# DLRM forward pass with three CIN layers and top MLP

A Trainium2 kernel in raw Bass, and a series of changes to it. Each change is traced through the code, then its result is given.

The kernel handles eight tiles of 128 rows, each as 16 groups of 8 rows; `tiles` writes out the first and last tile and loops over the six between. Pool gathers embeddings and adds partial sums, while SP loads weights and copies the transposed embeddings `x_f` into `x_same` and `x_shift`. PE makes the transposes and the matmuls of the CIN layers and the top MLP, taking the float32 operands of the first two layers as high and low parts that ACT and DVE make. ACT and DVE empty the PSUM banks, form the pairwise products and scale layer 1's chunks by `x_now`. Counted semaphores order everything: `wait` turns a tile number and an offset into a threshold, and layer 2 and the MLP of one tile run during the first groups of the next, or after the loop for the last tile.

## The inputs

The reference program's inputs, by name, type and shape:

~~~text
dense_ctx: float32 [1024, 16]
ids: int32 [1024, 39]
tbl_0: float32 [1250, 16]
tbl_1: float32 [12500, 16]
tbl_2: float32 [12500, 16]
tbl_3: float32 [125000, 16]
tbl_4: float32 [1000, 16]
tbl_5: float32 [1000, 16]
tbl_6: float32 [12500, 16]
tbl_7: float32 [12500, 16]
tbl_8: float32 [125000, 16]
tbl_9: float32 [1000, 16]
tbl_10: float32 [1250, 16]
tbl_11: float32 [1000, 16]
tbl_12: float32 [1000, 16]
tbl_13: float32 [1250, 16]
tbl_14: float32 [125000, 16]
tbl_15: float32 [1250, 16]
tbl_16: float32 [125000, 16]
tbl_17: float32 [1000, 16]
tbl_18: float32 [1000, 16]
tbl_19: float32 [125000, 16]
tbl_20: float32 [12500, 16]
tbl_21: float32 [125000, 16]
tbl_22: float32 [12500, 16]
tbl_23: float32 [12500, 16]
tbl_24: float32 [1250, 16]
tbl_25: float32 [1250, 16]
tbl_26: float32 [12500, 16]
tbl_27: float32 [125000, 16]
tbl_28: float32 [1000, 16]
tbl_29: float32 [125000, 16]
tbl_30: float32 [1250, 16]
tbl_31: float32 [1250, 16]
tbl_32: float32 [125000, 16]
tbl_33: float32 [1250, 16]
tbl_34: float32 [1250, 16]
tbl_35: float32 [12500, 16]
tbl_36: float32 [125000, 16]
tbl_37: float32 [12500, 16]
tbl_38: float32 [12500, 16]
W_top1: float32 [400, 512]
b_top1: float32 [512]
W_top2: float32 [512, 256]
b_top2: float32 [256]
W_top3: float32 [256, 1]
L0_rec_W0: float32 [128, 1521]
L0_rec_b0: float32 [128]
L0_rec_W1: float32 [128, 4992]
L0_rec_b1: float32 [128]
L0_rec_W2: float32 [128, 4992]
L0_rec_b2: float32 [128]
~~~

## The kernel

This version passes the check below.

~~~python
from contextlib import ExitStack
import concourse.bass as bass
from concourse import mybir
P = 128
B, F, D, H = 1024, 39, 16, 128
TILES = B // P
GB = P // D
GPT = P // GB
SHIFTS = (F + 1) // 2
WRAP = F + SHIFTS - 1
SPK = P // F
KR = SPK * F
KT = -(-SHIFTS // SPK)
KLAST = (SHIFTS - (KT - 1) * SPK) * F
QG = 4
QUARTERS = GPT // QG
QC = QG * P
LAYOUTS = SHIFTS + SPK
NDENSE, N1, N2 = 16, 512, 256
FJ = F + 1
JC = 4
CHUNKS = -(-F // JC)
DVE_CHUNKS = [1, 3, 5, 7]
ACT_CHUNKS = [0, 2, 4, 6, 8, 9]
DC, AC = len(DVE_CHUNKS), len(ACT_CHUNKS)
ACT_BANKS = 3
SLOTS = 4
STEPS = DC * JC
POOL_STEPS = AC - 1
PARTS = 2 + JC
PAIR = 2
PPT = GPT // PAIR
ZLEAD, XLEAD = 4, 3
L0_PLACES = [(0, 1), (0, 3), (0, 6), (0, 8), (0, 9), (1, 1), (1, 3)]
EARLY = 21
GATHER_PLACES = [1, 3, 5]
XT = 6
F32 = mybir.dt.float32
F32R = mybir.dt.float32r
I32 = mybir.dt.int32
ALU = mybir.AluOpType
ACT = mybir.ActivationFunctionType
AX_X = mybir.AxisListType.X
def wait(eng, sem, t, per_tile, n):
    if isinstance(t, int) and t * per_tile + n <= 0:
        return
    eng.wait_ge(sem, t * per_tile + n)
def chunk_j(c):
    return range(JC * c, min(JC * c + JC, F))
def dlrm_cin_kernel(nc, tables, ids, dense_t, w0a, w0b, b0, w1_t, b1, w2_t, b2,
                    wt1, bt1, wt2, bt2, wt3, identity, row_mask, out):
    ctx = ExitStack()
    with ctx:
        def sb(name, shape, dt=F32):
            return ctx.enter_context(nc.sbuf_tensor(name, shape, dt))
        def pb(name):
            return ctx.enter_context(nc.psum_tensor(name, [P, 512], F32))
        def sem(name):
            return ctx.enter_context(nc.semaphore(name))
        w1_hi = sb("w1_hi", [P, F * H], F32R)
        w1_lo = sb("w1_lo", [P, F * H], F32R)
        w2 = sb("w2", [P, F, H])
        w0_hi = sb("w0_hi", [KR, KT, H], F32R)
        w0_lo = sb("w0_lo", [KR, KT, H], F32R)
        wt1_z = sb("wt1_z", [P, 3, N1])
        wt1_dense = sb("wt1_dense", [NDENSE, N1])
        wt2_sb = sb("wt2_sb", [P, N1 // P, N2])
        wt3_sb = sb("wt3_sb", [P, N2 // P])
        bt1_sb = sb("bt1_sb", [P, N1 // P])
        bt2_sb = sb("bt2_sb", [P, N2 // P])
        b0_sb = sb("b0_sb", [P, 1])
        b0_16 = sb("b0_16", [P, 1])
        b1_rows = sb("b1_rows", [P, H])
        b2_sb = sb("b2_sb", [P, 1])
        b2_16 = sb("b2_16", [P, 1])
        ident = sb("ident", [P, P])
        mask = sb("mask", [P, GB])
        dense = sb("dense", [NDENSE, B])
        ids_tile = sb("ids_tile", [P, F], I32)
        emb = sb("emb", [P, WRAP * D])
        x_f = sb("x_f", [P, P, D])
        x_bd = sb("x_bd", [P, GPT, F])
        x_now = sb("x_now", [P, 4, FJ])
        x_same = sb("x_same", [P, 2, QC])
        x_shift = sb("x_shift", [P, 2, KT, QC])
        z = sb("z", [P, KT, P])
        z_hi = sb("z_hi", [P, 2, KT, PAIR * P], F32R)
        z_lo = sb("z_lo", [P, 2, KT, PAIR * P], F32R)
        x1_hi = sb("x1_hi", [P, 4 * P], F32R)
        x1_lo = sb("x1_lo", [P, 4 * P], F32R)
        scaled = sb("scaled", [P, SLOTS, JC * H])
        w0_two = scaled[0:KR, :, :].rearrange("p s n -> p (s n)")[:, 0:2 * KT * H].rearrange(
            "p (a k h) -> p a k h", a=2, k=KT)
        parts = sb("parts", [P, 2, PARTS, H])
        x2 = sb("x2", [P, 2, H])
        x_diag = sb("x_diag", [P, 2, GB, FJ])
        g_sb = sb("g_sb", [P, FJ, P])
        w1_raw = g_sb[:, 0:F, :].rearrange("k j h -> k (j h)")
        res0 = sb("res0", [P, P])
        z_top = sb("z_top", [P, 3, P])
        h1 = sb("h1", [P, N1 // P, P])
        h2 = sb("h2", [P, N2 // P, P])
        y_sb = x_f[64:65, 0:P // D, :].rearrange("p b d -> p (b d)")
        y_act = [pb(f"y_act{n}") for n in range(ACT_BANKS)]
        y_dve = [pb("y_dve0"), pb("y_dve1")]
        cin0 = pb("cin0")[:, 0:PAIR * P]
        g_ps = pb("g_ps")
        misc = pb("misc")
        s_ids = sem("ids_loaded")
        s_gather = sem("gathered")
        s_w1 = sem("w1_loaded")
        s_w0 = sem("w0_loaded")
        s_w2 = sem("w2_loaded")
        s_const = sem("consts_loaded")
        s_top = sem("top_loaded")
        s_ones = sem("ones_set")
        s_w1hi = sem("w1_hi_made")
        s_w1lo = sem("w1_lo_made")
        s_w0sum = sem("w0_summed")
        s_w0hi = sem("w0_hi_made")
        s_w0lo = sem("w0_lo_made")
        s_zhi = sem("z_hi_made")
        s_zlo = sem("z_lo_made")
        s_bias = sem("biases_made")
        s_xt = sem("x_transposed")
        s_xf = sem("x_f_written")
        s_xbd = sem("x_bd_written")
        s_z = sem("z_made")
        s_now = sem("x_now_made")
        s_wrap = sem("emb_wrapped")
        s_lay = [sem("x_laid_out_even"), sem("x_laid_out_odd")]
        s_cin0 = sem("cin0_summed")
        s_x1hi = sem("x1_hi_made")
        s_x1lo = sem("x1_lo_made")
        s_res0 = sem("res0_made")
        s_yact = sem("y_for_act")
        s_ydve = sem("y_for_dve")
        s_scaled = sem("scaled")
        s_steps = sem("dve_steps")
        s_pool = sem("pool_steps")
        s_x2 = sem("x2_made")
        s_diag = sem("x_diag_made")
        s_g = sem("g_summed")
        s_gc = sem("g_written")
        s_cin2 = sem("cin2_summed")
        s_ztop0 = sem("z_top0_made")
        s_ztop1 = sem("z_top1_made")
        s_ztop2 = sem("z_top2_made")
        s_h1p = sem("h1_summed")
        s_h1 = sem("h1_made")
        s_h2p = sem("h2_summed")
        s_h2 = sem("h2_made")
        s_yp = sem("y_summed")
        s_y = sem("y_made")
        s_out = sem("y_stored")
        block = ctx.enter_context(nc.Block())
        def tiles(eng, body):
            body(0, True, False)
            with eng.Fori(1, TILES - 1) as t:
                body(t, False, False)
            body(TILES - 1, False, True)
        @block.sync
        def _(sp):
            def load_ids(t, row=None):
                wait(sp, s_gather, t, 16 * F, 0)
                sp.dma_start(ids_tile[:, :], ids[bass.ds(t * P if row is None else row, P), :]).then_inc(s_ids, 16)
            load_ids(0)
            sp.dma_start(ident[:, :], identity).then_inc(s_const, 16)
            sp.dma_start(mask[:, :], row_mask).then_inc(s_const, 16)
            sp.dma_start(b0_sb[:, :], b0).then_inc(s_const, 16)
            sp.dma_start(b2_sb[:, :], b2).then_inc(s_const, 16)
            sp.dma_start(b1_rows[:, :], bass.AP(b1.tensor, 0, [[0, P], [1, H]])).then_inc(s_const, 16)
            sp.dma_start(w0_two[:, 0], w0a).then_inc(s_w0, 16)
            sp.dma_start(w0_two[:, 1], w0b).then_inc(s_w0, 16)
            sp.dma_start(w1_raw, w1_t).then_inc(s_w1, 16)
            sp.dma_start(w2[:, :, :], w2_t).then_inc(s_w2, 16)
            sp.dma_start(wt1_z[:, :, :], wt1[0:3 * H, :].rearrange("(l p) n -> p l n", p=P)).then_inc(s_top, 16)
            sp.dma_start(wt1_dense[:, :], wt1[3 * H:3 * H + NDENSE, :]).then_inc(s_top, 16)
            sp.dma_start(wt2_sb[:, :, :], wt2.rearrange("(l p) n -> p l n", p=P)).then_inc(s_top, 16)
            sp.dma_start(wt3_sb[:, :], wt3).then_inc(s_top, 16)
            sp.dma_start(bt1_sb[:, :], bt1).then_inc(s_top, 16)
            sp.dma_start(bt2_sb[:, :], bt2).then_inc(s_top, 16)
            sp.dma_start(dense[:, :], dense_t).then_inc(s_top, 16)
            def lay_out(t, q):
                wait(sp, s_z, t, GPT, QG * (q - 1))
                if q == 0:
                    wait(sp, s_xf, t, 4, 4)
                cols = x_f[:, :, :].rearrange("f b d -> f (b d)")[:, q * QC:(q + 1) * QC]
                for k in range(SPK):
                    sp.dma_start(x_same[k * F:(k + 1) * F, q % 2, :], cols[0:F, :]).then_inc(s_lay[q % 2], 16)
                for s in range(SHIFTS):
                    row = s % SPK * F
                    sp.dma_start(x_shift[row:row + F, q % 2, s // SPK, :], cols[s:s + F, :]).then_inc(s_lay[q % 2], 16)
            def store(t, row=None):
                wait(sp, s_y, t, 1, 1)
                sp.dma_start(out[:, bass.ds(t * P if row is None else row, P)], y_sb).then_inc(s_out, 16)
            def body(t, first, last):
                ids_row = out_row = None
                if not first and not last:
                    ids_row, out_row = sp.snap((t + 2) * P), sp.snap((t - 1) * P)
                lay_out(t, 2)
                if not first:
                    store(t - 1, out_row)
                lay_out(t, 3)
                if not last:
                    load_ids(t + 2, ids_row)
                    lay_out(t + 1, 0)
                    lay_out(t + 1, 1)
            load_ids(1)
            sp.wait_ge(s_ones, 2)
            lay_out(0, 0)
            lay_out(0, 1)
            tiles(sp, body)
            store(TILES - 1)
            sp.wait_ge(s_out, 16 * TILES)
        @block.gpsimd
        def _(pool):
            def gather(t, fields):
                for f in fields:
                    nc.gpsimd.indirect_dma_start(
                        out=emb[:, f * D:(f + 1) * D], out_offset=None, in_=tables[f],
                        in_offset=bass.IndirectOffsetOnAxis(ap=ids_tile[:, f:f + 1], axis=0),
                    ).then_inc(s_gather, 16)
            def gather_waits(t):
                wait(pool, s_ids, t, 16, 16)
                wait(pool, s_xt, t, XT, -2)
            def add(t, n, out_, a, b):
                wait(pool, s_pool, t, GPT * POOL_STEPS, n)
                nc.gpsimd.tensor_tensor(out_, a, b, ALU.add).then_inc(s_pool, 1)
            def body(t, first, last):
                for i in range(GPT):
                    total = parts[:, i % 2, 2:PARTS, :].rearrange("p s h -> p (s h)")
                    if i == GPT - EARLY // 3 and not last:
                        gather_waits(t + 2)
                    wait(pool, s_x2, t, GPT, i - 1)
                    for m in range(1, AC):
                        wait(pool, s_scaled, t, GPT * AC, AC * i + m + 1)
                        n = len(chunk_j(ACT_CHUNKS[m])) * H
                        slot = (AC * i + m) % SLOTS
                        add(t, POOL_STEPS * i + m - 1, total[:, 0:n],
                            scaled[:, (slot - 1) % SLOTS, :] if m == 1 else total[:, 0:n], scaled[:, slot, 0:n])
                        if m in GATHER_PLACES and not last:
                            n = GATHER_PLACES.index(m)
                            if i < (F - EARLY) // 3:
                                gather(t + 1, [EARLY + 3 * i + n])
                            if i >= GPT - EARLY // 3:
                                gather(t + 2, [3 * (i - GPT + EARLY // 3) + n])
            gather_waits(0)
            gather(0, range(F))
            gather_waits(1)
            gather(1, range(EARLY))
            tiles(pool, body)
        @block.scalar
        def _(act):
            def x_f_copy(t, a):
                wait(act, s_xt, t, XT, a + 1)
                if a == 0:
                    for odd in range(2):
                        wait(act, s_lay[odd], t, 16 * LAYOUTS * QUARTERS // 2, 0)
                nc.scalar.copy(x_f[0:WRAP, :, 4 * a:4 * a + 4].rearrange("f b d -> f d b"),
                               misc[0:WRAP, 0:4 * P].rearrange("f (d b) -> f d b", d=4)).then_inc(s_xf, 1)
            def z_high(t, i):
                wait(act, s_cin0, t, PPT, i // PAIR - 1)
                wait(act, s_z, t, GPT, i + 1)
                c = i % PAIR * P
                nc.scalar.copy(z_hi[0:KR, i // PAIR % 2, :, c:c + P], z[0:KR, :, :]).then_inc(s_zhi, 1)
            def x1_high(t, pair):
                wait(act, s_yact, t, GPT * AC, PAIR * AC * (pair - 1))
                wait(act, s_cin0, t, PPT, pair + 1)
                c = pair % 2 * PAIR * P
                nc.scalar.activation(x1_hi[:, c:c + PAIR * P], cin0, ACT.Identity, bias=b0_sb[:, 0:1]).then_inc(s_x1hi, 1)
            def g_copy(t, i):
                wait(act, s_g, t, GPT, i + 1)
                if i == 0:
                    wait(act, s_cin2, t, 1, 0)
                    wait(act, s_ztop1, t, 1, 0)
                nc.scalar.copy(g_sb[:, :, GB * i:GB * i + GB].rearrange("k j b -> k b j"),
                               g_ps[:, 0:GB * FJ].rearrange("k (b j) -> k b j", b=GB)).then_inc(s_gc, 1)
            def scale(t, i, m):
                c = ACT_CHUNKS[m]
                slot = (AC * i + m) % SLOTS
                wait(act, s_yact, t, GPT * AC, AC * i + m + 1)
                q = AC * i + m - SLOTS
                n = POOL_STEPS * (q // AC) + max(q % AC - 1, 0) + 1
                wait(act, s_pool, t, GPT * POOL_STEPS, n)
                for k, j in enumerate(chunk_j(c)):
                    ins = nc.scalar.activation(scaled[:, slot, k * H:(k + 1) * H],
                                               y_act[(AC * i + m) % ACT_BANKS][:, k * H:(k + 1) * H], ACT.Copy,
                                               scale=x_now[:, i % 4, j:j + 1])
                ins.then_inc(s_scaled, 1)
            def res1_copy(t):
                wait(act, s_gc, t, GPT, GPT)
                wait(act, s_h1p, t, 1, 0)
                nc.scalar.copy(z_top[:, 1, :], g_sb[:, F, :]).then_inc(s_ztop1, 1)
            def res2_copy(t):
                wait(act, s_cin2, t, 1, 1)
                nc.scalar.activation(z_top[:, 2, :], misc[:, 0:P], ACT.Identity, bias=b2_16[:, 0:1]).then_inc(s_ztop2, 1)
            def relu1(t):
                wait(act, s_h1p, t, 1, 1)
                wait(act, s_h2p, t, 1, 0)
                for m in range(N1 // P):
                    ins = nc.scalar.activation(h1[:, m, :], misc[:, m * P:(m + 1) * P], ACT.Relu, bias=bt1_sb[:, m:m + 1])
                ins.then_inc(s_h1, 1)
            def relu2(t):
                wait(act, s_h2p, t, 1, 1)
                wait(act, s_yp, t, 1, 0)
                for m in range(N2 // P):
                    ins = nc.scalar.activation(h2[:, m, :], misc[:, m * P:(m + 1) * P], ACT.Relu, bias=bt2_sb[:, m:m + 1])
                ins.then_inc(s_h2, 1)
            def y_copy(t):
                wait(act, s_yp, t, 1, 1)
                wait(act, s_out, t, 16, 0)
                nc.scalar.copy(y_sb, misc[0:1, 0:P]).then_inc(s_y, 1)
            def body(t, first, last):
                for i in range(GPT):
                    wait(act, s_now, t, GPT, i + 1)
                    scale(t, i, 0)
                    scale(t, i, 1)
                    if not (last and i + ZLEAD >= GPT):
                        z_high(t, i + ZLEAD)
                    scale(t, i, 2)
                    if not last and i in (7, 8):
                        x_f_copy(t + 1, 2 * (i - 7))
                    if i % PAIR == PAIR - 1 and not (last and i + 1 >= GPT):
                        x1_high(t, (i + 1) // PAIR)
                    scale(t, i, 3)
                    scale(t, i, 4)
                    scale(t, i, 5)
                    if not first:
                        if i == 1:
                            res1_copy(t - 1)
                            res2_copy(t - 1)
                        if i == 2:
                            relu1(t - 1)
                        if i == 3:
                            relu2(t - 1)
                        if i == 4:
                            y_copy(t - 1)
                    if i > 0:
                        g_copy(t, i - 1)
                    elif not first:
                        g_copy(t - 1, GPT - 1)
                    if not last and i in (7, 8):
                        x_f_copy(t + 1, 2 * (i - 7) + 1)
            act.wait_ge(s_w0sum, 1)
            nc.scalar.copy(w0_hi[:, :, :], w0_two[:, 0]).then_inc(s_w0hi, 1)
            act.wait_ge(s_w1, 16)
            nc.scalar.copy(w1_hi[:, :], w1_raw).then_inc(s_w1hi, 1)
            for a in range(4):
                x_f_copy(0, a)
            act.wait_ge(s_const, 80)
            for i in range(ZLEAD):
                z_high(0, i)
            x1_high(0, 0)
            act.wait_ge(s_top, 16 * 7)
            act.wait_ge(s_bias, 2)
            act.wait_ge(s_w1lo, 1)
            act.wait_ge(s_w0lo, 1)
            tiles(act, body)
            g_copy(TILES - 1, GPT - 1)
            res1_copy(TILES - 1)
            res2_copy(TILES - 1)
            relu1(TILES - 1)
            relu2(TILES - 1)
            y_copy(TILES - 1)
        @block.vector
        def _(dve):
            def x_bd_copy(t, half):
                wait(dve, s_xt, t, XT, 5 + half)
                g0 = half * GPT // 2
                wait(dve, s_now, t, GPT, g0 - GPT // 2)
                src = misc[:, 0:GPT // 2 * F].rearrange("p (g f) -> p g f", f=F)
                nc.vector.tensor_copy(x_bd[:, g0:g0 + GPT // 2, :], src).then_inc(s_xbd, 1)
            def wrap(t):
                wait(dve, s_gather, t, 16 * F, 16 * F)
                wait(dve, s_xt, t, XT, -2)
                nc.vector.tensor_copy(emb[:, F * D:WRAP * D], emb[:, 0:(WRAP - F) * D]).then_inc(s_wrap, 1)
            def products(t, i):
                q = i // QG
                wait(dve, s_lay[q % 2], t, 16 * LAYOUTS * QUARTERS // 2, 16 * LAYOUTS * (q // 2 + 1))
                wait(dve, s_zhi, t, GPT, i)
                wait(dve, s_zlo, t, GPT, i)
                cols = slice(i % QG * P, (i % QG + 1) * P)
                nc.vector.tensor_tensor(z[0:KR, :, :], x_same[0:KR, q % 2, cols].unsqueeze(1).broadcast_to([KR, KT, P]),
                                        x_shift[0:KR, q % 2, :, cols], ALU.mult).then_inc(s_z, 1)
            def z_low(t, i):
                wait(dve, s_cin0, t, PPT, i // PAIR - 1)
                wait(dve, s_zhi, t, GPT, i + 1)
                pair, c = i // PAIR % 2, i % PAIR * P
                nc.vector.tensor_tensor(z_lo[0:KR, pair, :, c:c + P], z[0:KR, :, :],
                                        z_hi[0:KR, pair, :, c:c + P].bitcast(F32), ALU.subtract).then_inc(s_zlo, 1)
            def x_now_copy(t, i):
                g = i % GPT
                wait(dve, s_xbd, t, 2, 2 * (i // GPT) + (1 if g < GPT // 2 else 2))
                wait(dve, s_scaled, t, GPT * AC, AC * (i - 3))
                wait(dve, s_steps, t, GPT * STEPS, STEPS * (i - 3))
                wait(dve, s_diag, t, GPT, i - 3)
                nc.vector.tensor_copy(x_now[:, i % 4, 0:F], x_bd[:, g, 0:F]).then_inc(s_now, 1)
            def res0_sum(t, pair):
                if pair % PPT == 0:
                    wait(dve, s_ztop0, t, 1, pair // PPT)
                wait(dve, s_x1hi, t, PPT, pair + 1)
                b = pair % PPT * PAIR * GB
                nc.vector.tensor_reduce(res0[:, b:b + PAIR * GB], cin0.rearrange("h (b d) -> h b d", d=D),
                                        AX_X, ALU.add).then_inc(s_res0, 1)
            def x1_low(t, pair):
                wait(dve, s_x1hi, t, PPT, pair + 1)
                wait(dve, s_yact, t, GPT * AC, PAIR * AC * (pair - 1))
                c = pair % 2 * PAIR * P
                nc.vector.scalar_tensor_tensor(out=x1_lo[:, c:c + PAIR * P], in0=cin0, scalar=b0_sb[:, 0:1],
                                               in1=x1_hi[:, c:c + PAIR * P].bitcast(F32), op0=ALU.add,
                                               op1=ALU.subtract).then_inc(s_x1lo, 1)
            def multiply_add(t, i, m):
                wait(dve, s_ydve, t, GPT * DC, DC * i + m + 1)
                bank = y_dve[(DC * i + m) % 2]
                for k, j in enumerate(chunk_j(DVE_CHUNKS[m])):
                    n = JC * m + k
                    acc = parts[:, i % 2, n % 2, :]
                    y = bank[:, k * H:(k + 1) * H]
                    x = x_now[:, i % 4, j:j + 1]
                    wait(dve, s_steps, t, GPT * STEPS, STEPS * i + n - 1)
                    if n == 0:
                        wait(dve, s_x2, t, GPT, i - 1)
                    if n == 1:
                        ins = nc.vector.tensor_scalar(acc, y, x, None, ALU.mult)
                    else:
                        ins = nc.vector.scalar_tensor_tensor(out=acc, in0=y, scalar=x,
                                                             in1=b1_rows[:, :] if n == 0 else acc,
                                                             op0=ALU.mult, op1=ALU.add)
                    ins.then_inc(s_steps, 1)
            def x2_sum(t, i):
                wait(dve, s_pool, t, GPT * POOL_STEPS, POOL_STEPS * (i + 1))
                wait(dve, s_steps, t, GPT * STEPS, STEPS * (i + 1))
                wait(dve, s_g, t, GPT, i - 1)
                nc.vector.tensor_reduce(x2[:, i % 2, :], parts[:, i % 2, :, :].rearrange("p s h -> p h s"), AX_X,
                                        ALU.add).then_inc(s_x2, 1)
            def x_diagonal(t, i):
                wait(dve, s_g, t, GPT, i - 1)
                nc.vector.tensor_tensor(x_diag[:, i % 2, :, :], mask[:, :].unsqueeze(2).broadcast_to([P, GB, FJ]),
                                        x_now[:, i % 4, :].unsqueeze(1).broadcast_to([P, GB, FJ]),
                                        ALU.mult).then_inc(s_diag, 1)
            def body(t, first, last):
                for i in range(GPT):
                    wait(dve, s_now, t, GPT, i + 1)
                    multiply_add(t, i, 0)
                    if not (last and i + ZLEAD >= GPT):
                        products(t, i + ZLEAD)
                    multiply_add(t, i, 1)
                    if i > 0:
                        x2_sum(t, i - 1)
                    elif not first:
                        x2_sum(t - 1, GPT - 1)
                    if not (last and i + ZLEAD >= GPT):
                        z_low(t, i + ZLEAD)
                    multiply_add(t, i, 2)
                    if i == GPT - 1:
                        wait(dve, s_res0, t, PPT, PPT)
                        wait(dve, s_h1p, t, 1, 0)
                        nc.vector.tensor_scalar(z_top[:, 0, :], res0[:, :], b0_16[:, 0:1], None,
                                                ALU.add).then_inc(s_ztop0, 1)
                    if i % PAIR == PAIR - 1 and not (last and i + 1 >= GPT):
                        x1_low(t, (i + 1) // PAIR)
                        res0_sum(t, (i + 1) // PAIR)
                    x_diagonal(t, i)
                    multiply_add(t, i, 3)
                    if not (last and i + XLEAD >= GPT):
                        x_now_copy(t, i + XLEAD)
                    if not last and i in (11, 13):
                        x_bd_copy(t + 1, int(i == 13))
                    if not last and i == 6:
                        wrap(t + 1)
            nc.vector.memset(x_now[:, :, F:FJ], 1.0).then_inc(s_ones, 1)
            nc.vector.memset(x_shift[:, :, KT - 1, :], 0.0).then_inc(s_ones, 1)
            dve.wait_ge(s_const, 80)
            nc.vector.tensor_scalar(b0_16[:, :], b0_sb[:, :], float(D), None, ALU.mult).then_inc(s_bias, 1)
            nc.vector.tensor_scalar(b2_16[:, :], b2_sb[:, :], float(D), None, ALU.mult).then_inc(s_bias, 1)
            dve.wait_ge(s_w0, 32)
            nc.vector.tensor_tensor(w0_two[:, 0], w0_two[:, 0], w0_two[:, 1], ALU.add).then_inc(s_w0sum, 1)
            dve.wait_ge(s_w0hi, 1)
            nc.vector.tensor_tensor(w0_lo[:, :, :], w0_two[:, 0], w0_hi[:, :, :].bitcast(F32),
                                    ALU.subtract).then_inc(s_w0lo, 1)
            dve.wait_ge(s_w1hi, 1)
            nc.vector.tensor_tensor(w1_lo[:, :], w1_raw, w1_hi[:, :].bitcast(F32),
                                    ALU.subtract).then_inc(s_w1lo, 1)
            wrap(0)
            x_bd_copy(0, 0)
            x_bd_copy(0, 1)
            for i in range(ZLEAD):
                products(0, i)
                z_low(0, i)
            for i in range(XLEAD):
                x_now_copy(0, i)
            res0_sum(0, 0)
            x1_low(0, 0)
            dve.wait_ge(s_bias, 2)
            dve.wait_ge(s_ones, 2)
            tiles(dve, body)
            x2_sum(TILES - 1, GPT - 1)
        @block.tensor
        def _(pe):
            def x_one_waits(t, a):
                if a == 0:
                    wait(pe, s_gather, t, 16 * F, 16 * F)
                    wait(pe, s_wrap, t, 1, 1)
                    wait(pe, s_y, t, 1, -1)
                    wait(pe, s_xbd, t, 2, 0)
                else:
                    wait(pe, s_xf, t, 4, a)
            def x_two_waits(t, half):
                wait(pe, s_xf, t, 4, 4)
                if half == 1:
                    wait(pe, s_xbd, t, 2, 1)
            def x_stage_one(t, a):
                for k in range(4):
                    d = 4 * a + k
                    ins = nc.tensor.transpose(misc[0:WRAP, k * P:(k + 1) * P],
                                              emb[:, :].rearrange("p (f d) -> p f d", d=D)[:, :, d], ident[:, :])
                ins.then_inc(s_xt, 1)
            def x_stage_two(t, half):
                for k in range(GPT // 2):
                    g = half * GPT // 2 + k
                    ins = nc.tensor.transpose(misc[:, k * F:(k + 1) * F], x_f[0:F, GB * g:GB * g + GB, :],
                                              ident[0:F, 0:F])
                ins.then_inc(s_xt, 1)
            def layer0(t, pair, k):
                if k == 0:
                    wait(pe, s_zlo, t, GPT, PAIR * pair + PAIR)
                    wait(pe, s_x1lo, t, PPT, pair)
                    wait(pe, s_res0, t, PPT, pair)
                rows = KR if k < KT - 1 else KLAST
                for n, (w, x) in enumerate(((w0_hi, z_hi), (w0_lo, z_hi), (w0_hi, z_lo))):
                    ins = nc.tensor.matmul(cin0, w[0:rows, k, :], x[0:rows, pair % 2, k, :],
                                           start=(k == 0 and n == 0), stop=(k == KT - 1 and n == 2))
                if k == KT - 1:
                    ins.then_inc(s_cin0, 1)
            def layer1_chunk(t, i, c):
                if c == 0:
                    wait(pe, s_x1lo, t, PPT, i // PAIR + 1)
                if c in ACT_CHUNKS:
                    n = AC * i + ACT_CHUNKS.index(c)
                    bank, ready = y_act[n % ACT_BANKS], s_yact
                    wait(pe, s_scaled, t, GPT * AC, n + 1 - ACT_BANKS)
                else:
                    n = DC * i + DVE_CHUNKS.index(c)
                    bank, ready = y_dve[n % 2], s_ydve
                    wait(pe, s_steps, t, GPT * STEPS, JC * (n - 1))
                lo, hi = JC * c * H, min(JC * c + JC, F) * H
                for p, (x, w) in enumerate(((x1_hi, w1_hi), (x1_hi, w1_lo), (x1_lo, w1_hi))):
                    ins = nc.tensor.matmul(bank[:, 0:hi - lo], x[:, i % 4 * P:(i % 4 + 1) * P], w[:, lo:hi], start=(p == 0), stop=(p == 2))
                ins.then_inc(ready, 1)
            def g_matmul(t, i):
                wait(pe, s_x2, t, GPT, i + 1)
                wait(pe, s_gc, t, GPT, i)
                nc.tensor.matmul(g_ps[:, 0:GB * FJ], x2[:, i % 2, :], x_diag[:, i % 2, :, :],
                                 start=True, stop=True).then_inc(s_g, 1)
            def layer2(t, js, last=False):
                for j in js:
                    if j == 0:
                        wait(pe, s_gc, t, GPT, GPT)
                        wait(pe, s_y, t, 1, 0)
                        wait(pe, s_xbd, t, 2, 2 if last else 4)
                    ins = nc.tensor.matmul(misc[:, 0:P], w2[:, j, :], g_sb[:, j, :], start=(j == 0), stop=(j == F - 1))
                    if j == F - 1:
                        ins.then_inc(s_cin2, 1)
            def top1(t, m):
                if m == 0:
                    wait(pe, s_ztop0, t, 1, 1)
                    wait(pe, s_ztop1, t, 1, 1)
                    wait(pe, s_ztop2, t, 1, 1)
                for k in range(3):
                    nc.tensor.matmul(misc[:, m * P:(m + 1) * P], wt1_z[:, k, m * P:(m + 1) * P], z_top[:, k, :],
                                     start=(k == 0), stop=False)
                ins = nc.tensor.matmul(misc[:, m * P:(m + 1) * P], wt1_dense[:, m * P:(m + 1) * P],
                                       dense[:, bass.ds(t * P, P)], start=False, stop=True)
                if m == N1 // P - 1:
                    ins.then_inc(s_h1p, 1)
            def top2(t, m):
                wait(pe, s_h1, t, 1, 1)
                for k in range(N1 // P):
                    ins = nc.tensor.matmul(misc[:, m * P:(m + 1) * P], wt2_sb[:, k, m * P:(m + 1) * P], h1[:, k, :],
                                           start=(k == 0), stop=(k == N1 // P - 1))
                if m == N2 // P - 1:
                    ins.then_inc(s_h2p, 1)
            def top3(t):
                wait(pe, s_h2, t, 1, 1)
                for k in range(N2 // P):
                    ins = nc.tensor.matmul(misc[0:1, 0:P], wt3_sb[:, k:k + 1], h2[:, k, :],
                                           start=(k == 0), stop=(k == N2 // P - 1))
                ins.then_inc(s_yp, 1)
            def body(t, first, last):
                for i in range(GPT):
                    for c in range(CHUNKS):
                        if not last and i in (7, 8) and c in (3, 7):
                            x_one_waits(t + 1, 2 * (i - 7) + (c == 7))
                        if not last and i in (11, 13) and c == 6:
                            x_two_waits(t + 1, int(i == 13))
                        layer1_chunk(t, i, c)
                        if (i % PAIR, c) in L0_PLACES and not (last and i + PAIR >= GPT):
                            layer0(t, i // PAIR + 1, L0_PLACES.index((i % PAIR, c)))
                        if c == 7:
                            if i > 0:
                                g_matmul(t, i - 1)
                            elif not first:
                                g_matmul(t - 1, GPT - 1)
                        if not first:
                            if i == 0 and c == 9:
                                layer2(t - 1, range(0, 4))
                            if i == 1 and c <= 6:
                                layer2(t - 1, range(4 + 5 * c, 9 + 5 * c))
                            if i == 2 and c in (4, 5, 6, 8):
                                top1(t - 1, (4, 5, 6, 8).index(c))
                            if i == 3 and c in (5, 6):
                                top2(t - 1, c - 5)
                            if i == 4 and c == 5:
                                top3(t - 1)
                        if not last:
                            if i in (7, 8) and c in (3, 7):
                                x_stage_one(t + 1, 2 * (i - 7) + (c == 7))
                            if i in (11, 13) and c == 6:
                                x_stage_two(t + 1, int(i == 13))
            pe.wait_ge(s_const, 80)
            for a in range(4):
                x_one_waits(0, a)
                x_stage_one(0, a)
            for half in range(2):
                x_two_waits(0, half)
                x_stage_two(0, half)
            pe.wait_ge(s_w0lo, 1)
            for k in range(KT):
                layer0(0, 0, k)
            pe.wait_ge(s_w1lo, 1)
            pe.wait_ge(s_w2, 16)
            pe.wait_ge(s_top, 16 * 7)
            tiles(pe, body)
            g_matmul(TILES - 1, GPT - 1)
            layer2(TILES - 1, range(F), last=True)
            for m in range(N1 // P):
                top1(TILES - 1, m)
            for m in range(N2 // P):
                top2(TILES - 1, m)
            top3(TILES - 1)
def kernel(**inputs):
    import numpy as np
    import concourse.bacc as bacc
    from concourse.bass_utils import run_bass_kernel_spmd
    nc = bacc.Bacc("TRN2", target_bir_lowering=False, num_devices=1)
    a = {k: np.asarray(v) for k, v in inputs.items()}
    w0 = np.concatenate([a["L0_rec_W0"], np.zeros((H, 1), np.float32)], axis=1)
    zero = F * F
    i1 = np.tile(np.arange(F), SHIFTS)
    i2 = (i1 + np.repeat(np.arange(SHIFTS), F)) % F
    order_a, order_b = np.full(KT * KR, zero), np.full(KT * KR, zero)
    order_a[:len(i1)] = i1 * F + i2
    order_b[:len(i1)] = np.where(i1 == i2, zero, i2 * F + i1)
    def pair_rows(order):
        return np.ascontiguousarray(w0[:, order].T.reshape(KT, KR, H).transpose(1, 0, 2))
    def by_k(w):
        return w.reshape(H, F, H).transpose(2, 1, 0)
    arrays = {f"tbl_{f}": a[f"tbl_{f}"] for f in range(F)}
    arrays |= {
        "ids": np.concatenate([a["ids"], a["ids"][:P]]),
        "dense_t": a["dense_ctx"].T,
        "w0a": pair_rows(order_a), "w0b": pair_rows(order_b), "b0": a["L0_rec_b0"].reshape(H, 1),
        "w1_t": by_k(a["L0_rec_W1"]).reshape(H, F * H), "b1": a["L0_rec_b1"],
        "w2_t": by_k(a["L0_rec_W2"]), "b2": a["L0_rec_b2"].reshape(H, 1),
        "wt1": a["W_top1"], "bt1": a["b_top1"].reshape(N1 // P, P).T,
        "wt2": a["W_top2"], "bt2": a["b_top2"].reshape(N2 // P, P).T,
        "wt3": a["W_top3"].reshape(N2 // P, P).T,
        "identity": np.eye(P, dtype=np.float32),
        "row_mask": np.repeat(np.eye(GB, dtype=np.float32), D, axis=0),
    }
    arrays = {f"in_{k}": np.ascontiguousarray(v) for k, v in arrays.items()}
    args = [nc.dram_tensor(k, v.shape, mybir.dt.from_np(v.dtype), kind="ExternalInput").ap() for k, v in arrays.items()]
    out = nc.dram_tensor("out_y", (1, B), F32, kind="ExternalOutput").ap()
    dlrm_cin_kernel(nc, args[:F], *args[F:], out)
    r = run_bass_kernel_spmd(nc, [arrays], core_ids=[0])
    return r.results[0]["out_y"].reshape(B, 1)
~~~

## The check

Each version is built for the chip and then run in the instruction-level simulator with its race detector on. The run must end, and the outputs must be finite and agree with the reference within bounds. A version can fail by a data race (a PSUM bank conflict among them), a semaphore race, a deadlock, NaN or inf, wrong values, a read of memory that it has not written, or a refusal by the build. The simulator fills memory that was never written with NaN and refuses most reads of bytes that still belong to an earlier tile.

## Change 1, to the kernel above

~~~diff
--- before.py
+++ after.py
@@ -31,7 +31,9 @@
 PAIR = 2
 PPT = GPT // PAIR
 ZLEAD, XLEAD = 4, 3
-L0_PLACES = [(0, 1), (0, 3), (0, 6), (0, 8), (0, 9), (1, 1), (1, 3)]
+L0_PLACES = [(0, 3), (0, 4), (0, 6), (0, 8), (0, 9), (1, 0), (1, 1)]
+X_ONE_PLACES = [(7, 1), (7, 8), (8, 5), (9, 1)]
+X_F_PLACES = [(7, 1), (8, 0), (8, 4), (9, 1)]
 EARLY = 21
 GATHER_PLACES = [1, 3, 5]
 XT = 6
@@ -314,18 +316,20 @@
             def body(t, first, last):
                 for i in range(GPT):
                     wait(act, s_now, t, GPT, i + 1)
-                    scale(t, i, 0)
-                    scale(t, i, 1)
-                    if not (last and i + ZLEAD >= GPT):
-                        z_high(t, i + ZLEAD)
-                    scale(t, i, 2)
-                    if not last and i in (7, 8):
-                        x_f_copy(t + 1, 2 * (i - 7))
-                    if i % PAIR == PAIR - 1 and not (last and i + 1 >= GPT):
-                        x1_high(t, (i + 1) // PAIR)
-                    scale(t, i, 3)
-                    scale(t, i, 4)
-                    scale(t, i, 5)
+                    for m in range(AC):
+                        scale(t, i, m)
+                        if m == 0:
+                            if i > 1:
+                                g_copy(t, i - 2)
+                            elif not first:
+                                g_copy(t - 1, GPT - 2 + i)
+                        if m == 1:
+                            if i % PAIR == PAIR - 1 and not (last and i + 1 >= GPT):
+                                x1_high(t, (i + 1) // PAIR)
+                            if not (last and i + ZLEAD >= GPT):
+                                z_high(t, i + ZLEAD)
+                        if not last and (i, m) in X_F_PLACES:
+                            x_f_copy(t + 1, X_F_PLACES.index((i, m)))
                     if not first:
                         if i == 1:
                             res1_copy(t - 1)
@@ -336,12 +340,6 @@
                             relu2(t - 1)
                         if i == 4:
                             y_copy(t - 1)
-                    if i > 0:
-                        g_copy(t, i - 1)
-                    elif not first:
-                        g_copy(t - 1, GPT - 1)
-                    if not last and i in (7, 8):
-                        x_f_copy(t + 1, 2 * (i - 7) + 1)
             act.wait_ge(s_w0sum, 1)
             nc.scalar.copy(w0_hi[:, :, :], w0_two[:, 0]).then_inc(s_w0hi, 1)
             act.wait_ge(s_w1, 16)
@@ -357,6 +355,7 @@
             act.wait_ge(s_w1lo, 1)
             act.wait_ge(s_w0lo, 1)
             tiles(act, body)
+            g_copy(TILES - 1, GPT - 2)
             g_copy(TILES - 1, GPT - 1)
             res1_copy(TILES - 1)
             res2_copy(TILES - 1)
@@ -446,23 +445,24 @@
                     if not (last and i + ZLEAD >= GPT):
                         products(t, i + ZLEAD)
                     multiply_add(t, i, 1)
+                    if i % PAIR == PAIR - 1 and not (last and i + 1 >= GPT):
+                        x1_low(t, (i + 1) // PAIR)
+                    multiply_add(t, i, 2)
                     if i > 0:
                         x2_sum(t, i - 1)
                     elif not first:
                         x2_sum(t - 1, GPT - 1)
-                    if not (last and i + ZLEAD >= GPT):
-                        z_low(t, i + ZLEAD)
-                    multiply_add(t, i, 2)
                     if i == GPT - 1:
                         wait(dve, s_res0, t, PPT, PPT)
                         wait(dve, s_h1p, t, 1, 0)
                         nc.vector.tensor_scalar(z_top[:, 0, :], res0[:, :], b0_16[:, 0:1], None,
                                                 ALU.add).then_inc(s_ztop0, 1)
                     if i % PAIR == PAIR - 1 and not (last and i + 1 >= GPT):
-                        x1_low(t, (i + 1) // PAIR)
                         res0_sum(t, (i + 1) // PAIR)
+                    multiply_add(t, i, 3)
                     x_diagonal(t, i)
-                    multiply_add(t, i, 3)
+                    if not (last and i + ZLEAD >= GPT):
+                        z_low(t, i + ZLEAD)
                     if not (last and i + XLEAD >= GPT):
                         x_now_copy(t, i + XLEAD)
                     if not last and i in (11, 13):
@@ -590,23 +590,21 @@
             def body(t, first, last):
                 for i in range(GPT):
                     for c in range(CHUNKS):
-                        if not last and i in (7, 8) and c in (3, 7):
-                            x_one_waits(t + 1, 2 * (i - 7) + (c == 7))
+                        if not last and (i, c) in X_ONE_PLACES:
+                            x_one_waits(t + 1, X_ONE_PLACES.index((i, c)))
                         if not last and i in (11, 13) and c == 6:
                             x_two_waits(t + 1, int(i == 13))
                         layer1_chunk(t, i, c)
                         if (i % PAIR, c) in L0_PLACES and not (last and i + PAIR >= GPT):
                             layer0(t, i // PAIR + 1, L0_PLACES.index((i % PAIR, c)))
-                        if c == 7:
+                        if c == CHUNKS - 1:
                             if i > 0:
                                 g_matmul(t, i - 1)
                             elif not first:
                                 g_matmul(t - 1, GPT - 1)
                         if not first:
-                            if i == 0 and c == 9:
-                                layer2(t - 1, range(0, 4))
-                            if i == 1 and c <= 6:
-                                layer2(t - 1, range(4 + 5 * c, 9 + 5 * c))
+                            if i == 1 and c >= 2:
+                                layer2(t - 1, range(5 * (c - 2), min(5 * (c - 2) + 5, F)))
                             if i == 2 and c in (4, 5, 6, 8):
                                 top1(t - 1, (4, 5, 6, 8).index(c))
                             if i == 3 and c in (5, 6):
@@ -614,8 +612,8 @@
                             if i == 4 and c == 5:
                                 top3(t - 1)
                         if not last:
-                            if i in (7, 8) and c in (3, 7):
-                                x_stage_one(t + 1, 2 * (i - 7) + (c == 7))
+                            if (i, c) in X_ONE_PLACES:
+                                x_stage_one(t + 1, X_ONE_PLACES.index((i, c)))
                             if i in (11, 13) and c == 6:
                                 x_stage_two(t + 1, int(i == 13))
             pe.wait_ge(s_const, 80)
~~~

The change moves layer0, x_stage_one, g_matmul, layer2 and x_f_copy to other chunks, runs g_copy two groups behind, and reorders z_high, x1_high, x1_low, x2_sum, x_diagonal and z_low within a group. Two things are to be checked: whether X_ONE_PLACES and X_F_PLACES alternate so that neither engine waits on the other's later work, and whether all GPT g_copy calls of a tile precede layer2's reads of g_sb.

PE issues `x_stage_one` after chunks 1 and 8 of group 7, chunk 5 of group 8 and chunk 1 of group 9. ACT reaches its `x_f_copy` calls after `scale` on chunk 2 of group 7, chunks 0 and 8 of group 8 and chunk 2 of group 9. In chunk order that is 7.1, 7.2, 7.8, 8.0, 8.5, 8.8, 9.1, 9.2. Stage `a` waits for `a` copies and copy `a` for `a + 1` stages, so each of these waits names at most the entry before it; stage 0's other waits end with `wrap` in DVE's group 6. `x1_high`, ahead of copy 0, needs `layer0` from chunk 1 of group 7, also earlier.

`g_copy(t, i - 2)` follows `scale(t, i, 0)` and supplies the `s_gc` of 16t + i - 1 that `g_matmul(t, i - 1)` wants after chunk 9. Groups 14 and 15 are copied in groups 0 and 1 of the next tile. `layer2` waits for all 16 copies after chunk 2 of group 1, and of PE's work the sixteenth needs nothing past group 0's `g_matmul` and chunk 0 of group 1.

The next `g_copy(t, 0)` waits for `s_cin2` and `s_ztop1`, so `g_sb` has been read. After the loop two calls take `s_gc` from 126 to 128.

Verdict: it passes the check.

Result: the version passed the check.

## Change 2, to the kernel above

~~~diff
--- before.py
+++ after.py
@@ -377,7 +377,7 @@
                 nc.vector.tensor_copy(emb[:, F * D:WRAP * D], emb[:, 0:(WRAP - F) * D]).then_inc(s_wrap, 1)
             def products(t, i):
                 q = i // QG
-                wait(dve, s_lay[q % 2], t, 16 * LAYOUTS * QUARTERS // 2, 16 * LAYOUTS * (q // 2 + 1))
+                wait(dve, s_lay[q % 2], t, 16 * LAYOUTS * QUARTERS // 2, 16 * LAYOUTS * (q // 2 + q % 2))
                 wait(dve, s_zhi, t, GPT, i)
                 wait(dve, s_zlo, t, GPT, i)
                 cols = slice(i % QG * P, (i % QG + 1) * P)
@@ -446,13 +446,13 @@
                     if not (last and i + ZLEAD >= GPT):
                         products(t, i + ZLEAD)
                     multiply_add(t, i, 1)
+                    if i % PAIR == PAIR - 1 and not (last and i + 1 >= GPT):
+                        x1_low(t, (i + 1) // PAIR)
+                    multiply_add(t, i, 2)
                     if i > 0:
                         x2_sum(t, i - 1)
                     elif not first:
                         x2_sum(t - 1, GPT - 1)
-                    if not (last and i + ZLEAD >= GPT):
-                        z_low(t, i + ZLEAD)
-                    multiply_add(t, i, 2)
                     if i == GPT - 1:
                         wait(dve, s_res0, t, PPT, PPT)
                         wait(dve, s_h1p, t, 1, 0)
~~~

The change computes the s_lay count in products from q // 2 + q % 2, and in the vector body adds an x1_low call, removes the z_low call and puts x2_sum after multiply_add(t, i, 2). Two things are to be checked: whether products reads x_same and x_shift only after their quarter has landed, and whether s_zlo and s_x1lo rise once per group and once per pair.

`products(0, 0)` has `q` = 0, so its count is 16 * 23 * (0 + 0) = 0 and `wait` returns at once. It reads all seven slices of `x_shift[0:KR, 0, :, cols]`. The memset fills only slice `KT - 1`; `lay_out(0, 0)` fills the rest, waiting for `s_xf` >= 4, then issuing three `x_same` DMAs and 20 `x_shift` DMAs. DVE arrives behind `x_bd_copy(0, 1)`, which needs the same `s_xf` of 4 and then 16 transposes and two copies.

The Trainium skill's page "DMA: Bandwidth & Descriptors" gives a DMA about 2 µs of fixed cost and makes its completion semaphore the ordering. With no wait on `s_lay`, the product reads `x_shift` bytes not yet written. Quarter 2 is short too: one layout is awaited instead of two.

The second place is also faulty. No `z_low` remains in the body, so `s_zlo` stops at 4 while `products(0, 5)` wants 5, and `x1_low` runs twice per pair. Those lie inside `tiles(dve, body)`, after the prologue loop where the unwritten read occurs.

Verdict: it reads memory that it has not written, or goes out of bounds.

Result: the version read memory that it had not written, or went out of bounds.

~~~text
RuntimeError: Attempt to read data for sbuf tensor x_shift (id: 31) accessed memory that's partially uninitialized
~~~

## Change 3, on top of change 1

~~~diff
--- before.py
+++ after.py
@@ -31,7 +31,7 @@
 PAIR = 2
 PPT = GPT // PAIR
 ZLEAD, XLEAD = 4, 3
-L0_PLACES = [(0, 3), (0, 4), (0, 6), (0, 8), (0, 9), (1, 0), (1, 1)]
+L0_PLACES = [(0, 1), (0, 3), (0, 5), (0, 7), (0, 9), (1, 0), (1, 1)]
 X_ONE_PLACES = [(7, 1), (7, 8), (8, 5), (9, 1)]
 X_F_PLACES = [(7, 1), (8, 0), (8, 4), (9, 1)]
 EARLY = 21
@@ -447,11 +447,11 @@
                     multiply_add(t, i, 1)
                     if i % PAIR == PAIR - 1 and not (last and i + 1 >= GPT):
                         x1_low(t, (i + 1) // PAIR)
-                    multiply_add(t, i, 2)
                     if i > 0:
                         x2_sum(t, i - 1)
                     elif not first:
                         x2_sum(t - 1, GPT - 1)
+                    multiply_add(t, i, 2)
                     if i == GPT - 1:
                         wait(dve, s_res0, t, PPT, PPT)
                         wait(dve, s_h1p, t, 1, 0)
@@ -597,7 +597,7 @@
                         layer1_chunk(t, i, c)
                         if (i % PAIR, c) in L0_PLACES and not (last and i + PAIR >= GPT):
                             layer0(t, i // PAIR + 1, L0_PLACES.index((i % PAIR, c)))
-                        if c == CHUNKS - 1:
+                        if c == 7:
                             if i > 0:
                                 g_matmul(t, i - 1)
                             elif not first:
~~~

The change spreads layer0 over chunks 1, 3, 5, 7 and 9 of even groups, puts x2_sum before multiply_add(t, i, 2), and issues g_matmul after chunk 7. Two things are to be checked: whether layer0's waits on s_zlo, s_x1lo and s_res0 at chunk 1 need no later tensor-engine work, and whether g_matmul's waits on s_x2 and s_gc after chunk 7 need none either.

`layer0` for pair `i / 2 + 1` starts after chunk 1 of even group `i`. Its `s_zlo` wait ends with `z_low` of group `i + 3`, made in DVE's group `i - 1`. Its `s_x1lo` count is the one that chunk 0 of group `i` already required, and the `res0_sum` it waits for, of pair `i / 2`, also stands in group `i - 1`. That stretch of DVE needs chunk 7 of group `i - 1`, `z_high` behind chunk 2 there, and `g_matmul` of group `i - 3`, issued in group `i - 2`. All precede the new place. In tile 0 the prologue supplies 4, 1 and 1, the counts asked.

`g_matmul(t, i - 1)` waits for `x2_sum(t, i - 1)`, which follows `multiply_add(t, i, 1)` on chunk 3 and, in odd groups, `x1_low`, fed by `layer0` at chunk 1 and `x1_high` after chunk 2. Its Pool sums come from group `i - 1`.

The `s_gc` count of 16t + i - 1 comes from `g_copy(t, i - 2)` after `scale(t, i, 0)`, and that copy needs the preceding group's `g_matmul`. In group 2 it also needs `s_cin2`, raised in group 1. Every source precedes chunk 7.

Verdict: it passes the check.

Result: the version passed the check.

## Change 4, on top of change 3

~~~diff
--- before.py
+++ after.py
@@ -31,7 +31,7 @@
 PAIR = 2
 PPT = GPT // PAIR
 ZLEAD, XLEAD = 4, 3
-L0_PLACES = [(0, 1), (0, 3), (0, 5), (0, 7), (0, 9), (1, 0), (1, 1)]
+L0_PLACES = [(0, 3), (0, 4), (0, 6), (0, 8), (0, 9), (1, 0), (1, 1)]
 X_ONE_PLACES = [(7, 1), (7, 8), (8, 5), (9, 1)]
 X_F_PLACES = [(7, 1), (8, 0), (8, 4), (9, 1)]
 EARLY = 21
@@ -447,11 +447,11 @@
                     multiply_add(t, i, 1)
                     if i % PAIR == PAIR - 1 and not (last and i + 1 >= GPT):
                         x1_low(t, (i + 1) // PAIR)
+                    multiply_add(t, i, 2)
                     if i > 0:
                         x2_sum(t, i - 1)
                     elif not first:
                         x2_sum(t - 1, GPT - 1)
-                    multiply_add(t, i, 2)
                     if i == GPT - 1:
                         wait(dve, s_res0, t, PPT, PPT)
                         wait(dve, s_h1p, t, 1, 0)
~~~

The change starts layer0 at chunk 3 of even groups, with L0_PLACES as before the preceding edit, and puts x2_sum after multiply_add(t, i, 2), while g_matmul stays after chunk 7. Two things are to be checked: whether the x2_sum that g_matmul waits for depends only on chunks issued before it, and whether layer0 finishes cin0 before any chunk that x1_high or x1_low must precede.

`x2_sum(t, i - 1)` follows `multiply_add(t, i, 2)`, which consumes `DVE_CHUNKS[2]` = 5 of group `i`. Ahead of it DVE uses chunks 1 and 3, `products`, whose `s_zhi` and `s_zlo` counts were reached in group `i - 1`, and in odd groups `x1_low`. `x2_sum` itself wants `s_pool` of 80t + 5i, fed by chunk 9 of group `i - 1`, and `g_matmul` of group `i - 3`. PE issues `g_matmul(t, i - 1)` after chunk 7, so chunk 5 is already out, and chunk 7 waits for nothing past `multiply_add(t, i, 1)`.

`layer0` runs after chunks 3, 4, 6, 8 and 9 of the even group and 0 and 1 of the odd one; its last step raises `s_cin0`. `x1_high` follows `scale` on chunk 2 and `x1_low` the use of chunk 3. The first reader of the new pair is chunk 0 of the next even group, held by its `s_x1lo` wait.

Both writers also wait for `s_yact` of 96t + 12(pair - 1). Matmuls complete in program order, by the Trainium skill's page "TensorE: Matmul & The Clock Gate", so pair - 2 has left that half of `x1_hi` and `x1_lo`.

Verdict: it passes the check.

Result: the version passed the check.
